# A change to a kernel

A Trainium2 kernel in raw Bass. Each change is traced through the code before it is run; then its result is given, and at the end why.

## The inputs

From the reference program:

~~~python
kernel_name = 'mk_metaformer_d1_conv_nhwc256_r4_55d271'
~~~

The reference program's inputs, by name, type and shape:

~~~text
x: float32 [1, 16, 128, 64]
L0_conv_ln_g: float32 [64]
L0_conv_ln_b: float32 [64]
L0_conv_Wq: float32 [64, 128]
L0_conv_Wkv: float32 [64, 256]
L0_conv_Wg: float32 [64, 128]
L0_conv_bg: float32 [128]
L0_conv_Wo: float32 [128, 64]
L0_conv_bo: float32 [64]
L0_ffn_Wr: float32 [64, 8]
L0_ffn_br: float32 [8]
L0_ffn_W1: float32 [8, 64, 128]
L0_ffn_b1: float32 [8, 128]
L0_ffn_W2: float32 [8, 128, 64]
L0_ffn_b2: float32 [8, 64]
L0_ffn_gamma: float32 [64]
L0_ffn_beta: float32 [64]
~~~

## The kernel

This version passes the check below. Parts that the changes do not touch are left out, as marked.

~~~python
from contextlib import ExitStack
import concourse.bass as bass
from concourse import mybir
F32 = mybir.dt.float32
F16 = mybir.dt.float16
U32 = mybir.dt.uint32
ALU = mybir.AluOpType
ACT = mybir.ActivationFunctionType
AX = mybir.AxisListType.X
ROWS, TOK, DIM = 16, 128, 64
HEADS, HD = 8, 16
INNER = HEADS * HD
EXPERTS, HID = 8, 128
TOKENS = ROWS * TOK
CHUNK = 4
CHUNKS = ROWS // CHUNK
EPS_OUTER, EPS_LN = 1e-6, 1e-5
CAPACITY = float(-(-TOKENS * 5 // (4 * EXPERTS)))
WSCALE = 64.0
SLOT, STACK = HD, 4 * HD
SHIFT = 3 * HD
QK = HEADS * STACK
STACKS = 2 * QK
VCOLS = 32
V_BUFS = 6
STEPS = ROWS + 9
S1_LATE, Q_LATE, U_LATE, GATED_LATE, OUT_LATE = 2, 3, 4, 5, 6
GROUPS = ((0, 2), (2, 4), (4, 8), (8, 12), (12, 16))
GROUP_LOAD = (0, 0, 1, 2, 2)
LOADS = ((0, 4), (4, 8), (8, 16))
CHUNK_LOAD = (0, 1, 2, 2)
MOMENTS_AT, CENTER_AT, SCALE_AT = (0, 0, 0, 1, 2), (0, 0, 0, 2, 3), (0, 0, 1, 3, 4)
SPLIT_AT, TRANSPOSE_AT = (0, 0, 2, 4, 6), (0, 1, 3, 5, 7)
V_BG, V_BO, V_GAMMA, V_BETA, V_ALL = 0, 128, 192, 256, 320
W_COLS = 4 * INNER
WARM_START, WARM_NORM, WARM_ROUTING = 4, 1, 5
def group_of(s):
    return next(g for g, (first, end) in enumerate(GROUPS) if first <= s < end)
def metaformer_kernel(nc, x, w, vectors, columns, w1, w2, b2, out):
    x_d = x.rearrange("p (s d) -> p s d", d=DIM)
    out_d = out.rearrange("p (s d) -> p s d", d=DIM)
    ctx = ExitStack()
    with ctx:
        def sb(name, shape, dt=F32):
            return ctx.enter_context(nc.sbuf_tensor(name, shape, dt))
        def sem(name):
            return ctx.enter_context(nc.semaphore(name))
# ... lines 48 to 65 left out
        ident = sb("ident", [128, 128])
        ident16 = sb("ident16", [128, 128], F16)
        ones = sb("ones", [128, 128])
        table_warm = sb("table_warm", [TOK, 1])
        neg_half = sb("neg_half", [TOK, ROWS])
        w_hi = sb("w_hi", [2 * DIM, 4 * INNER], F16)
        w_lo = sb("w_lo", [2 * DIM, 4 * INNER], F16)
        stats = sb("stats", [TOK, ROWS, 6])
# ... lines 74 to 83 left out
        q2_t = sb("q2_t", [128, 2, 4, TOK], F16)
# ... lines 85 to 92 left out
        og_t = sb("og_t", [INNER, 2, TOK])
# ... lines 94 to 96 left out
        tn = sb("tn", [TOK, ROWS, DIM])
        tn_split = sb("tn_split", [TOK, ROWS, 2, DIM], F16)
        tn_t = sb("tn_t", [2 * DIM, ROWS, TOK], F16)
        tc = sb("tc", [TOK, ROWS, DIM])
        t_beta = sb("t_beta", [TOK, ROWS, DIM])
# ... lines 102 to 114 left out
        b2_sel = sb("b2_sel", [TOK, DIM])
        w1_sel = sb("w1_sel", [2 * DIM, 2, 2, HID], F16)
        w2_sel = sb("w2_sel", [HID, 2, DIM])
        b1_sel = sb("b1_sel", [HID, 2])
# ... lines 119 to 125 left out
        zn = sb("zn", [TOK, ROWS, DIM])
        zg = sb("zg", [TOK, ROWS, DIM])
        res = sb("res", [TOK, ROWS, DIM])
        B_PROJ, B_TURN, B_S1, B_S2, B_U, B_UT = 0, 1, 2, 4, 6, 7
        single = {b: ctx.enter_context(nc.psum_tensor(f"bank{b}", [128, 512], F32)) for b in (B_PROJ, B_TURN)}
        pairs = {b: ctx.enter_context(nc.psum_tensor(f"banks{b}", [128, 1024], F32)) for b in (B_S1, B_S2)}
        single.update({b: ctx.enter_context(nc.psum_tensor(f"bank{b}", [128, 512], F32)) for b in (B_U, B_UT)})
        bank = [single[i][:, :] if i in single else pairs[i // 2 * 2][:, i % 2 * 512:i % 2 * 512 + 512] for i in range(8)]
        proj_p = bank[B_PROJ][:, :]
        w_p = bank[B_S2][:, :]
        ogt_p = bank[B_TURN][:, 0:TOK]
        tq2_p = bank[B_UT][:, 256:512].bitcast(F16).rearrange("c (p t) -> c p t", p=4)
        s1_p = [bank[B_S1 + a][:, :].rearrange("q (p k) -> q p k", p=4) for a in range(2)]
        s2_p = [bank[B_S2 + a][:, :].rearrange("k (p q) -> k p q", p=4) for a in range(2)]
        s1_both_p = pairs[B_S1][:, :].rearrange("q (a p k) -> q a p k", a=2, p=4)
        s2_both_p = pairs[B_S2][:, :].rearrange("k (a p q) -> k a p q", a=2, p=4)
        u_p = bank[B_U][:, 0:2 * TOK].rearrange("c (a q) -> c a q", a=2)
        ut_p = bank[B_UT][:, 0:2 * TOK].rearrange("q (h c) -> q h c", h=HEADS)
        y_p = bank[B_U][:, 2 * TOK:2 * TOK + DIM]
        x_tp_p = bank[B_TURN][:, 128:384].bitcast(F16).rearrange("c (s t) -> c s t", s=CHUNK)
        tn_tp_p = [bank[B_S1 + c][:, 0:256].bitcast(F16).rearrange("c (s t) -> c s t", s=CHUNK)
                   for c in range(CHUNKS)]
        mean_p = bank[B_TURN][0:DIM, 0:1]
        logits_p = bank[B_PROJ][0:1, 0:EXPERTS]
        shares_p = bank[7][:, 0:2]
        z_p = [bank[c][:, 0:CHUNK * DIM].rearrange("t (s d) -> t s d", s=CHUNK) for c in range(CHUNKS)]
        ld = {n: sem(f"loaded_{n}") for n in ("x0", "x1", "x2", "w", "vectors", "columns", "w1", "w2", "b2")}
        pool_order = sem("pool_order")
        dve_order = sem("dve_order")
        consts = sem("consts")
        ident_ok = sem("ident_ok")
        buffers_ok = sem("buffers_ok")
        fold_ok, w_folded, w_hi_ok, w_lo_ok = sem("fold_ok"), sem("w_folded"), sem("w_hi_ok"), sem("w_lo_ok")
        w1_hi_ok, w1_lo_ok = sem("w1_hi_ok"), sem("w1_lo_ok")
        mv_ok, rstd_ok, centered_ok, xn_ok = sem("mv_ok"), sem("rstd_ok"), sem("centered_ok"), sem("xn_ok")
        x_hi_ok, x_split_ok, x_tp, x_t_ok = sem("x_hi_ok"), sem("x_split_ok"), sem("x_tp"), sem("x_t_ok")
        x_bo_ok = sem("x_bo_ok")
        stats2_ok, mv2_ok, rstd2_ok, tn_ok = sem("stats2_ok"), sem("mv2_ok"), sem("rstd2_ok"), sem("tn_ok")
        tc_ok = sem("tc_ok")
        tn_hi_ok, tn_split_ok, tn_tp, tn_t_ok = sem("tn_hi_ok"), sem("tn_split_ok"), sem("tn_tp"), sem("tn_t_ok")
        proj_done, qkg_ok, proj_copied = sem("proj_done"), sem("qkg_ok"), sem("proj_copied")
        split_ok, gate_ok, tanh_done = sem("split_ok"), sem("gate_ok"), sem("tanh_done")
        stack_turned = [sem("stack_turned_even"), sem("stack_turned_odd")]
        s1_done, max_done = sem("s1_done"), sem("max_done")
        tq2_done, tq2_copied = sem("tq2_done"), sem("tq2_copied")
        s2_done, exp_done = sem("s2_done"), sem("exp_done")
        pv_done, u_copied, ut_done, ut_read = sem("pv_done"), sem("u_copied"), sem("ut_done"), sem("ut_read")
        og_ok, ogt_done, ogt_copied = sem("og_ok"), sem("ogt_done"), sem("ogt_copied")
        wo_done, t_ok = sem("wo_done"), sem("t_ok")
        mean_done, mean_ok, logits_done = sem("mean_done"), sem("mean_ok"), sem("logits_done")
        r_max, r_exp, top_i_ok = sem("r_max"), sem("r_exp"), sem("top_i_ok")
# ... lines 177 to 186 left out
        WIDE = [TOK, CHUNK, DIM]
        def live(s):
            return 0 <= s < ROWS
        def stack_slots(b, q_slot, k_slot):
            return bass.AP(stack, b * STACKS + q_slot * SLOT,
                           [[4 * STACKS, TOK], [QK + (k_slot - q_slot) * SLOT, 2], [STACK, HEADS], [1, HD]])
        def stack_twice(b):
            return bass.AP(stack, b * STACKS, [[4 * STACKS, TOK], [QK + SLOT, 2], [STACK, HEADS], [SLOT, 2], [1, HD]])
        def pair(b, which, p):
            first = which * QK + 2 * STACK * p
            return stack[:, b, first:first + 2 * STACK]
        @block.sync
        def _(sp):
            def load_x(n):
                r = slice(*LOADS[n])
                sp.dma_start(x_all[:, r, :], x_d[:, r, :]).then_inc(ld[f"x{n}"], 16)
            load_x(0)
            sp.wait_ge(ld["x0"], 16)
            load_x(1)
            load_x(2)
            sp.dma_start(columns_in[:, :], columns).then_inc(ld["columns"], 16)
            sp.dma_start(w1_in[:, :, :], w1.rearrange("d (e f) -> d e f", e=EXPERTS)).then_inc(ld["w1"], 16)
            sp.dma_start(w2_in[:, :, :], w2.rearrange("f (e d) -> f e d", e=EXPERTS)).then_inc(ld["w2"], 16)
            sp.dma_start(b2_b[:, :, :], b2.unsqueeze(0).broadcast_to([TOK, EXPERTS, DIM])).then_inc(ld["b2"], 16)
            def turn_stacks(s):
                sp.wait_ge(split_ok, s + 1)
                if s >= 2:
                    sp.wait_ge(stack_turned[s % 2], 16 * (s // 2))
                if s >= 4:
                    sp.wait_ge(s2_done, s - 3)
                sp.dma_start(qk_t[:, s % 4].rearrange("c a p t -> c (a p) t"), stack[:, s % 4, :],
                             transpose=True).then_inc(stack_turned[s % 2], 16)
            sp.wait_ge(buffers_ok, 1)
            for s in range(ROWS):
                turn_stacks(s)
            for c in range(CHUNKS - 1):
                r = slice(c * CHUNK, (c + 1) * CHUNK)
                sp.wait_ge(res_ok[c], 1)
                sp.dma_start(out_d[:, r, :], res[:, r, :]).then_inc(stored, 16)
            sp.wait_ge(stored, 16 * CHUNKS)
        @block.scalar
        def _(act):
            act.dma_start(w_in[:, :], w).then_inc(ld["w"], 16)
            act.wait_ge(consts, 2)
            nc.scalar.activation(table_warm[:, :], neg_half[:, 0:1], ACT.Exp)
            act.dma_start(vectors_b[:, :], vectors.broadcast_to([TOK, V_ALL])).then_inc(ld["vectors"], 16)
            def high_x(c):
                r = slice(*GROUPS[c])
                act.wait_ge(xn_ok, c + 1)
                nc.scalar.activation(x_split[:, r, 0, :], xn[:, r, :], ACT.Identity, bias=ones[:, 0:1]).then_inc(x_hi_ok, 1)
            def copy_x_t(c):
                act.wait_ge(x_tp, c + 1)
                first, end = GROUPS[c]
                nc.scalar.activation(x_t[:, first:end, :], x_tp_p[:, 0:end - first, :], ACT.Copy).then_inc(x_t_ok, 1)
            def projections(s):
                b = s % 4
                act.wait_ge(proj_done, s + 1)
                if s >= 4:
                    act.wait_ge(split_ok, s - 3)
                    act.wait_ge(gate_ok, s - 3)
                    act.wait_ge(tq2_done, s - 3)
                qk = proj_p[:, 0:2 * INNER].rearrange("t (a h c) -> t a h c", a=2, h=HEADS)
                nc.scalar.activation(stack_twice(b), qk.unsqueeze(3).broadcast_to([TOK, 2, HEADS, 2, HD]), ACT.Copy,
                                     scale=1 / WSCALE)
                nc.scalar.activation(qkg[:, b, :], proj_p[:, 0:3 * INNER], ACT.Copy,
                                     scale=1 / WSCALE).then_inc(qkg_ok, 1)
                if s >= V_BUFS:
                    act.wait_ge(pv_done, s - V_BUFS + 1)
                nc.scalar.activation(v_aug[:, s % V_BUFS, :, 0:HD],
                                     proj_p[:, 3 * INNER:4 * INNER].rearrange("t (h c) -> t h c", h=HEADS),
                                     ACT.Copy, scale=1 / WSCALE).then_inc(proj_copied, 1)
            def gates(s):
                b = s % 4
                act.wait_ge(gate_ok, s + 2)
                if s >= 4:
                    act.wait_ge(ut_read, s - 2)
                nc.scalar.activation(th[:, b:b + 2, :], gate[:, b:b + 2, :], ACT.Tanh, scale=0.5).then_inc(tanh_done, 1)
            def probabilities(s):
                act.wait_ge(s2_done, s + 1)
                if s >= 2:
                    act.wait_ge(pv_done, s - 1)
                nc.scalar.activation(prob[:, s % 2], s2_both_p, ACT.Exp, scale=HD ** -0.5).then_inc(exp_done, 1)
            def outputs(s):
                b = s % 2
                act.wait_ge(pv_done, s + 1)
                if s >= 2:
                    act.wait_ge(ut_done, s - 1)
                nc.scalar.activation(u_sb[:, b], u_p, ACT.Copy).then_inc(u_copied, 1)
            def gated(s):
                b = s % 2
                act.wait_ge(ogt_done, s + 1)
                if s >= 2:
                    act.wait_ge(wo_done, s - 1)
                nc.scalar.activation(og_t[:, b, :], ogt_p, ACT.Copy).then_inc(ogt_copied, 1)
            def high_t(c):
                r = slice(c * CHUNK, (c + 1) * CHUNK)
                act.wait_ge(tn_ok, c + 1)
                nc.scalar.activation(tn_split[:, r, 0, :], tn[:, r, :], ACT.Copy).then_inc(tn_hi_ok, 1)
            def copy_tn_t(c):
                act.wait_ge(tn_tp, c + 1)
                nc.scalar.activation(tn_t[:, c * CHUNK:(c + 1) * CHUNK, :], tn_tp_p[c], ACT.Copy).then_inc(tn_t_ok, 1)
            high_x(0)
            act.wait_ge(w_folded, 1)
            nc.scalar.activation(w_hi[:, :], w_p, ACT.Copy, scale=WSCALE).then_inc(w_hi_ok, 1)
            copy_x_t(0)
            for t in range(STEPS):
                for c in range(1, len(GROUPS)):
                    if t == SPLIT_AT[c]:
                        high_x(c)
                for c in range(1, len(GROUPS)):
                    if t == TRANSPOSE_AT[c]:
                        copy_x_t(c)
                if t == 15:
                    high_t(0)
                if t == 19:
                    high_t(1)
                if live(t):
                    projections(t)
                if live(t - U_LATE):
                    outputs(t - U_LATE)
                if live(t - GATED_LATE):
                    gated(t - GATED_LATE)
                if live(t - 2) and t % 2 == 0:
                    gates(t - 2)
                if live(t - Q_LATE):
                    probabilities(t - Q_LATE)
            copy_tn_t(0)
            copy_tn_t(1)
            high_t(2)
            def exponentials(n, src, width):
                act.wait_ge(r_max, n + 1)
                nc.scalar.activation(soft[0:1, n, 0:width], src, ACT.Exp, bias=soft_max[0:1, n:n + 1],
                                     accum_out=soft_sum[0:1, n:n + 1]).then_inc(r_exp, 1)
            high_t(3)
# ... lines 321 to 325 left out
            nc.scalar.activation(table_warm[:, :], neg_half[:, 0:1], ACT.Gelu)
            act.wait_ge(b1_sel_ok, 2)
            for c in range(CHUNKS):
                for j in range(2):
                    n = 2 * c + j
                    act.wait_ge(fc1_done, n + 1)
                    nc.scalar.activation(hid[:, j, c * 512:(c + 1) * 512], bank[n][:, :], ACT.Gelu,
                                         bias=b1_sel[:, j:j + 1], scale=1 / WSCALE).then_inc(gelu_done, 1)
            for c in range(CHUNKS - 1):
                if c < 2:
                    act.wait_ge(zg_pool_ok, c + 1)
                else:
                    act.wait_ge(zg_ok, 1)
                act.wait_ge(rstd3_ok, c + 1)
                for s in range(c * CHUNK, (c + 1) * CHUNK):
                    last = nc.scalar.activation(zn[:, s, :], zg[:, s, :], ACT.Copy, scale=rstd3[:, s:s + 1])
                last.then_inc(zn_ok, 1)
            r = slice((CHUNKS - 1) * CHUNK, ROWS)
            act.wait_ge(res_ok[CHUNKS - 1], 1)
            act.dma_start(out_d[:, r, :], res[:, r, :]).then_inc(stored, 16)
        @block.vector
        def _(dve):
            order = [0]
            def then_next(instruction):
                order[0] += 1
                instruction.then_inc(dve_order, 1)
                dve.wait_ge(dve_order, order[0])
            nc.vector.memset(ones[:, :], 1.0).then_inc(consts, 1)
            nc.vector.memset(neg_half[:, :], -0.5).then_inc(consts, 1)
            def wide(c):
                first, end = GROUPS[c]
                return slice(first, end), [TOK, end - first, DIM]
            def moments(c):
                rows = range(*GROUPS[c])
                dve.wait_ge(ld[f"x{GROUP_LOAD[c]}"], 16)
                for s in rows:
                    last = nc.vector.bn_stats(stats[:, s, :], x_all[:, s, :])
                then_next(last)
                for s in rows:
                    last = nc.vector.bn_aggr(mv[:, s, :], stats[:, s, :])
                last.then_inc(mv_ok, 1)
            def center_x(c):
                r, shape = wide(c)
                dve.wait_ge(mv_ok, c + 1)
                nc.vector.tensor_tensor(xn[:, r, :], x_all[:, r, :], mv[:, r, 0:1].broadcast_to(shape),
                                        ALU.subtract).then_inc(centered_ok, 1)
            def scale_x(c):
                r, shape = wide(c)
                dve.wait_ge(centered_ok, c + 1)
                dve.wait_ge(rstd_ok, c + 1)
                nc.vector.tensor_tensor(xn[:, r, :], xn[:, r, :], rstd[:, r].unsqueeze(2).broadcast_to(shape),
                                        ALU.mult).then_inc(xn_ok, 1)
            def low_x(c):
                r, _ = wide(c)
                dve.wait_ge(xn_ok, c + 1)
                dve.wait_ge(x_hi_ok, c + 1)
                nc.vector.scalar_tensor_tensor(out=x_split[:, r, 1, :], in0=xn[:, r, :], scalar=1.0, in1=x_split[:, r, 0, :],
                                               op0=ALU.add, op1=ALU.subtract).then_inc(x_split_ok, 1)
            def fold_norm():
                dve.wait_ge(ld["w"], 16)
                then_next(nc.vector.tensor_scalar(gain[:, :], ln_b, ln_g, 1.0 / DIM, ALU.subtract, ALU.mult))
                dve.wait_ge(ident_ok, 1)
                nc.vector.tensor_scalar(fold[:, :, :], ident[0:DIM, 0:DIM].unsqueeze(1).broadcast_to([DIM, 2, DIM]),
                                        ln_g, gain[:, 0:1], ALU.mult, ALU.add).then_inc(fold_ok, 1)
            def maxima(s):
                b = s % 4
                dve.wait_ge(s1_done, s + 1)
                q = stack[:, b, 0:QK].rearrange("t (p a c) -> t a p c", p=4, a=2)
                nc.vector.tensor_reduce(q[:, :, :, SHIFT], s1_both_p, AX, ALU.max, negate=True).then_inc(max_done, 1)
            def copy_q(s):
                b = s % 2
                dve.wait_ge(tq2_done, s + 1)
                if s >= 2:
                    dve.wait_ge(s2_done, s - 1)
                nc.vector.tensor_copy(q2_t[:, b], tq2_p).then_inc(tq2_copied, 1)
            def gate_outputs(s):
                b = s % 4
                dve.wait_ge(ut_done, s + 1)
                dve.wait_ge(tanh_done, s // 2 + 1)
                if s >= 4:
                    dve.wait_ge(og_ok, s - 3)
                nc.vector.reciprocal(rden[:, b, :], ut_p[:, :, HD])
                nc.vector.scalar_tensor_tensor(out=og1[:, b, :].rearrange("t (h c) -> t h c", h=HEADS),
                                               in0=th[:, b, :].rearrange("t (h c) -> t h c", h=HEADS), scalar=1.0,
                                               in1=ut_p[:, :, 0:HD], op0=ALU.add, op1=ALU.mult).then_inc(ut_read, 1)
            def residual(s):
                dve.wait_ge(wo_done, s + 1)
                dve.wait_ge(x_bo_ok, s // CHUNK + 1)
                nc.vector.tensor_tensor(t_all[:, s, :], y_p, x_bo[:, s, :], ALU.add).then_inc(t_ok, 1)
            def row_stats(s):
                dve.wait_ge(t_ok, s + 1)
                nc.vector.bn_stats(stats2[:, s, :], t_all[:, s, :]).then_inc(stats2_ok, 1)
            def row_moments(s):
                dve.wait_ge(stats2_ok, s + 1)
                nc.vector.bn_aggr(mv2[:, s, :], stats2[:, s, :]).then_inc(mv2_ok, 1)
            def norm_t(c):
                r = slice(c * CHUNK, (c + 1) * CHUNK)
                dve.wait_ge(mv2_ok, (c + 1) * CHUNK)
                nc.vector.tensor_tensor(tc[:, r, :], t_all[:, r, :], mv2[:, r, 0:1].broadcast_to(WIDE),
                                        ALU.subtract).then_inc(tc_ok, 1)
                dve.wait_ge(tc_ok, c + 1)
                dve.wait_ge(rstd2_ok, c + 1)
                nc.vector.tensor_tensor(tn[:, r, :], tc[:, r, :], rstd2[:, r].unsqueeze(2).broadcast_to(WIDE),
                                        ALU.mult).then_inc(tn_ok, 1)
            moments(0)
            center_x(0)
            fold_norm()
            scale_x(0)
            moments(1)
            low_x(0)
            center_x(1)
            dve.wait_ge(w_hi_ok, 1)
            nc.vector.scalar_tensor_tensor(out=w_lo[:, :], in0=w_p, scalar=WSCALE, in1=w_hi[:, :],
                                           op0=ALU.mult, op1=ALU.subtract).then_inc(w_lo_ok, 1)
            scale_x(1)
            for t in range(STEPS):
                for c in range(1, len(GROUPS)):
                    if t == SPLIT_AT[c]:
                        low_x(c)
                for c in range(2, len(GROUPS)):
                    if t == SCALE_AT[c]:
                        scale_x(c)
                for c in range(2, len(GROUPS)):
                    if t == MOMENTS_AT[c]:
                        moments(c)
                for c in range(2, len(GROUPS)):
                    if t == CENTER_AT[c]:
                        center_x(c)
                if t == 1:
                    dve.wait_ge(buffers_ok, 1)
                if live(t - S1_LATE):
                    maxima(t - S1_LATE)
                if live(t - U_LATE):
                    gate_outputs(t - U_LATE)
                if live(t - OUT_LATE):
                    residual(t - OUT_LATE)
                if live(t - S1_LATE):
                    copy_q(t - S1_LATE)
                if live(t - OUT_LATE - 1):
                    row_stats(t - OUT_LATE - 1)
                if live(t - OUT_LATE - 2):
                    row_moments(t - OUT_LATE - 2)
            norm_t(2)
            norm_t(3)
            dve.wait_ge(mean_done, 1)
            nc.vector.tensor_scalar(mean_col[:, :], mean_p, 1.0 / TOKENS, None, ALU.mult).then_inc(mean_ok, 1)
            dve.wait_ge(logits_done, 1)
            nc.vector.tensor_reduce(soft_max[0:1, 0:1], logits_p, AX, ALU.max, negate=True).then_inc(r_max, 1)
            dve.wait_ge(r_exp, 1)
            then_next(nc.vector.reciprocal(soft_inv[0:1, 0:1], soft_sum[0:1, 0:1]))
            then_next(nc.vector.tensor_scalar(capped[0:1, :], soft[0:1, 0, :], soft_inv[0:1, 0:1], CAPACITY / TOKENS,
                                              ALU.mult, ALU.min))
            nc.vector.tensor_reduce(soft_max[0:1, 1:2], capped[0:1, :], AX, ALU.max, negate=True).then_inc(r_max, 1)
            dve.wait_ge(r_exp, 2)
            then_next(nc.vector.reciprocal(soft_inv[0:1, 1:2], soft_sum[0:1, 1:2]))
# ... lines 481 to 503 left out
            def add_z(c):
                r = slice(c * CHUNK, (c + 1) * CHUNK)
                dve.wait_ge(fc2_done, c + 1)
                dve.wait_ge(tn_b2_ok, c + 1)
                nc.vector.tensor_tensor(z[:, r, :], z_p[c], tn_b2[:, r, :], ALU.add).then_inc(z_ok, 1)
            def stats_z(c):
                dve.wait_ge(z_ok, c + 1)
                for s in range(c * CHUNK, (c + 1) * CHUNK):
                    last = nc.vector.bn_stats(stats3[:, s, :], z[:, s, :])
                last.then_inc(stats3_ok, 1)
            def moments_z(c):
                dve.wait_ge(stats3_ok, c + 1)
                for s in range(c * CHUNK, (c + 1) * CHUNK):
                    last = nc.vector.bn_aggr(mv3[:, s, :], stats3[:, s, :])
                last.then_inc(mv3_ok, 1)
            def center_z(c):
                r = slice(c * CHUNK, (c + 1) * CHUNK)
                dve.wait_ge(mv3_ok, c + 1)
                nc.vector.tensor_tensor(zc[:, r, :], z[:, r, :], mv3[:, r, 0:1].broadcast_to(WIDE), ALU.subtract).then_inc(zc_ok, 1)
            def weight_z(c):
                r = slice(c * CHUNK, (c + 1) * CHUNK)
                dve.wait_ge(zc_ok, c + 1)
                dve.wait_ge(ld["vectors"], 16)
                nc.vector.tensor_tensor(zg[:, r, :], zc[:, r, :], gamma_b.unsqueeze(1).broadcast_to(WIDE),
                                        ALU.mult).then_inc(zg_ok, 1)
# ... lines 529 to 549 left out
        def _(pool):
            order = [0]
            def then_next(instruction):
                order[0] += 1
                instruction.then_inc(pool_order, 1)
                pool.wait_ge(pool_order, order[0])
            def power(c, mv_, rstd_, scale, eps, rstd_sem):
                r = slice(*c)
                then_next(nc.gpsimd.tensor_scalar(rstd_[:, r], mv_[:, r, 1], scale, eps, ALU.mult, ALU.add))
                nc.gpsimd.tensor_tensor(rstd_[:, r], rstd_[:, r], neg_half[:, r], ALU.pow).then_inc(rstd_sem, 1)
            def power_x(c):
                pool.wait_ge(mv_ok, c + 1)
                power(GROUPS[c], mv, rstd, 1.0 + EPS_LN, EPS_LN * EPS_OUTER, rstd_ok)
            def add_bo(c):
                r = slice(c * CHUNK, (c + 1) * CHUNK)
                pool.wait_ge(ld[f"x{CHUNK_LOAD[c]}"], 16)
                pool.wait_ge(ld["vectors"], 16)
                nc.gpsimd.tensor_tensor(x_bo[:, r, :], x_all[:, r, :], bo_b.unsqueeze(1).broadcast_to(WIDE),
                                        ALU.add).then_inc(x_bo_ok, 1)
            def power_t(c):
                pool.wait_ge(mv2_ok, (c + 1) * CHUNK)
                power((c * CHUNK, (c + 1) * CHUNK), mv2, rstd2, 1.0, EPS_LN, rstd2_ok)
            def center_t(c):
                r = slice(c * CHUNK, (c + 1) * CHUNK)
                pool.wait_ge(mv2_ok, (c + 1) * CHUNK)
                nc.gpsimd.tensor_tensor(tc[:, r, :], t_all[:, r, :], mv2[:, r, 0:1].broadcast_to(WIDE),
                                        ALU.subtract).then_inc(tc_ok, 1)
            def scale_t(c):
                r = slice(c * CHUNK, (c + 1) * CHUNK)
                pool.wait_ge(tc_ok, c + 1)
                pool.wait_ge(rstd2_ok, c + 1)
                nc.gpsimd.tensor_tensor(tn[:, r, :], tc[:, r, :], rstd2[:, r].unsqueeze(2).broadcast_to(WIDE),
                                        ALU.mult).then_inc(tn_ok, 1)
            def low_t(c):
                r = slice(c * CHUNK, (c + 1) * CHUNK)
                pool.wait_ge(tn_ok, c + 1)
                pool.wait_ge(tn_hi_ok, c + 1)
                nc.gpsimd.tensor_tensor(tn_split[:, r, 1, :], tn[:, r, :], tn_split[:, r, 0, :], ALU.subtract).then_inc(tn_split_ok, 1)
            def add_beta(c):
                r = slice(c * CHUNK, (c + 1) * CHUNK)
                pool.wait_ge(ld["vectors"], 16)
                pool.wait_ge(t_ok, (c + 1) * CHUNK)
                nc.gpsimd.tensor_tensor(t_beta[:, r, :], t_all[:, r, :], beta_b.unsqueeze(1).broadcast_to(WIDE),
                                        ALU.add).then_inc(t_beta_ok, 1)
            def gate_input(s):
                b = s % 4
                pool.wait_ge(qkg_ok, s + 1)
                if s >= 4:
                    pool.wait_ge(tanh_done, (s - 4) // 2 + 1)
                nc.gpsimd.tensor_tensor(gate[:, b, :], qkg[:, b, 2 * INNER:3 * INNER], bg_b, ALU.add).then_inc(gate_ok, 1)
            def low(s):
                b = s % 4
                pool.wait_ge(qkg_ok, s + 1)
                nc.gpsimd.tensor_tensor(stack_slots(b, 2, 0),
                                        qkg[:, b, 0:2 * INNER].rearrange("t (a h c) -> t a h c", a=2, h=HEADS),
                                        stack_slots(b, 0, 1), ALU.subtract).then_inc(split_ok, 1)
            def divide(s):
                b = s % 4
                pool.wait_ge(ut_read, s + 1)
                if s >= 4:
                    pool.wait_ge(ogt_done, s - 3)
                nc.gpsimd.tensor_tensor(og[:, b, :].rearrange("t (h c) -> t h c", h=HEADS),
                                        og1[:, b, :].rearrange("t (h c) -> t h c", h=HEADS),
                                        rden[:, b, :].unsqueeze(2).broadcast_to([TOK, HEADS, HD]),
                                        ALU.mult).then_inc(og_ok, 1)
            pool.wait_ge(consts, 2)
            nc.gpsimd.affine_select(out=ident[:, :], in_=ones[:, :], compare_op=ALU.is_equal, fill=0.0, base=0,
                                    pattern=[[-1, 128]], channel_multiplier=1).then_inc(ident_ok, 1)
            pool.wait_ge(ident_ok, 1)
            nc.gpsimd.tensor_copy(ident16[:, :], ident[:, :]).then_inc(ident_ok, 1)
            for first in (0, QK):
                v = stack[:, :, first:first + QK].rearrange("t b (h c) -> t b h c", c=STACK)
# ... lines 622 to 625 left out
            then_next(nc.gpsimd.memset(v_aug[:, :, :, HD], 2.0))
            pool.sem_inc(buffers_ok, 1)
            power_x(0)
            power_x(1)
            for t in range(STEPS):
                if t in (3, 6, 8, 10):
                    add_bo((3, 6, 8, 10).index(t))
                for c in range(2):
# ... lines 634 to 637 left out
                    if t == 14 + 4 * c:
                        scale_t(c)
                    if t == 15 + 4 * c:
                        low_t(c)
                if live(t):
                    low(t)
                    if t == 0:
                        pool.wait_ge(ld["vectors"], 16)
                    gate_input(t)
                for c in range(2, len(GROUPS)):
                    if t == MOMENTS_AT[c]:
                        power_x(c)
                if live(t - U_LATE):
                    divide(t - U_LATE)
            power_t(2)
            power_t(3)
            low_t(2)
            low_t(3)
            for c in range(CHUNKS):
                add_beta(c)
            pool.wait_ge(top_i_ok, 1)
            expert = [pool.value_load(top_i[0:1, j:j + 1], min_val=0, max_val=EXPERTS - 1) for j in range(2)]
            pool.wait_ge(ld["columns"], 16)
            for j in range(2):
                nc.gpsimd.tensor_copy(b1_sel[:, j:j + 1], b1_t[:, bass.ds(expert[j], 1)]).then_inc(b1_sel_ok, 1)
            pool.wait_ge(ld["b2"], 16)
# ... lines 664 to 675 left out
            for c in range(CHUNKS):
                pool.wait_ge(mv3_ok, c + 1)
                power((c * CHUNK, (c + 1) * CHUNK), mv3, rstd3, 1.0, EPS_LN, rstd3_ok)
                if c < 2:
                    r = slice(c * CHUNK, (c + 1) * CHUNK)
                    pool.wait_ge(zc_ok, c + 1)
                    pool.wait_ge(ld["vectors"], 16)
                    nc.gpsimd.tensor_tensor(zg[:, r, :], zc[:, r, :], gamma_b.unsqueeze(1).broadcast_to(WIDE),
                                            ALU.mult).then_inc(zg_pool_ok, 1)
                if 0 < c < CHUNKS - 1:
                    r = slice((c - 1) * CHUNK, c * CHUNK)
                    pool.wait_ge(zn_ok, c)
                    nc.gpsimd.tensor_tensor(res[:, r, :], zn[:, r, :], t_beta[:, r, :], ALU.add).then_inc(res_ok[c - 1], 1)
        @block.tensor
        def _(pe):
            def transpose_x(c):
                pe.wait_ge(x_split_ok, c + 1)
                if c > 0:
                    pe.wait_ge(x_t_ok, c)
                if TRANSPOSE_AT[c] > GATED_LATE:
                    pe.wait_ge(ogt_copied, TRANSPOSE_AT[c] - GATED_LATE)
                first, end = GROUPS[c]
                for i in range(end - first):
                    last = nc.tensor.transpose(x_tp_p[:, i, :], x_split[:, first + i].rearrange("t l d -> t (l d)"),
                                               ident16[:, :])
                last.then_inc(x_tp, 1)
            def project(s):
                pe.wait_ge(x_t_ok, group_of(s) + 1)
                if s > 0:
                    pe.wait_ge(proj_copied, s)
                if s == 0:
                    pe.wait_ge(w_hi_ok, 1)
                nc.tensor.matmul(proj_p, x_t[:, s, :], w_hi[:, :], start=True, stop=False)
                if s == 0:
                    pe.wait_ge(w_lo_ok, 1)
                nc.tensor.matmul(proj_p, x_t[:, s, :], w_lo[:, :], start=False, stop=True).then_inc(proj_done, 1)
            def scores(s):
                b = s % 4
                pe.wait_ge(stack_turned[s % 2], 16 * (s // 2 + 1))
                if s > 0:
                    pe.wait_ge(max_done, s)
                for p in range(4):
                    for a in range(2):
                        r = slice(64 * a, 64 * a + SHIFT)
                        last = nc.tensor.matmul(s1_p[a][:, p, :], qk_t[r, b, 0, p, :], qk_t[r, b, 1, p, :],
                                                start=True, stop=True)
                last.then_inc(s1_done, 1)
            def transpose_q(s):
                b = s % 4
                pe.wait_ge(max_done, s + 1)
                if s > 0:
                    pe.wait_ge(tq2_copied, s)
                if s > 1:
                    pe.wait_ge(ut_read, s - 1)
                for p in range(4):
                    last = nc.tensor.transpose(tq2_p[:, p, :], pair(b, 0, p), ident16[:, :])
                last.then_inc(tq2_done, 1)
            def shifted_scores(s):
                b = s % 2
                pe.wait_ge(tq2_copied, s + 1)
                if s > 0:
                    pe.wait_ge(exp_done, s)
                for p in range(4):
                    for a in range(2):
                        r = slice(64 * a, 64 * a + STACK)
                        last = nc.tensor.matmul(s2_p[a][:, p, :], qk_t[r, s % 4, 1, p, :], q2_t[r, b, p, :],
                                                start=True, stop=True)
                last.then_inc(s2_done, 1)
            def values(s):
                b = s % V_BUFS
                pe.wait_ge(exp_done, s + 1)
                pe.wait_ge(proj_copied, s + 1)
                if s > 0:
                    pe.wait_ge(u_copied, s)
                if s > 2:
                    pe.wait_ge(t_ok, s - 2)
                for a in range(2):
                    for p in range(4):
                        last = nc.tensor.matmul(u_p[32 * p:32 * p + 32, a, :], v_aug[:, b, 2 * p + a, :],
                                                prob[:, s % 2, a, p, :], start=True, stop=True)
                last.then_inc(pv_done, 1)
            def transpose_outputs(s):
                pe.wait_ge(u_copied, s + 1)
                pe.wait_ge(tq2_copied, min(s + 2, ROWS))
                if s == ROWS - 1:
                    pe.wait_ge(ut_read, s)
                for a in range(2):
                    last = nc.tensor.transpose(ut_p.rearrange("q (p a) c -> q p a c", a=2)[:, :, a, :],
                                               u_sb[:, s % 2, a, :], ident[:, :])
                last.then_inc(ut_done, 1)
            def transpose_gated(s):
                pe.wait_ge(og_ok, s + 1)
                pe.wait_ge(x_t_ok, sum(at <= s + GATED_LATE for at in TRANSPOSE_AT))
                if s > 0:
                    pe.wait_ge(ogt_copied, s)
                nc.tensor.transpose(ogt_p, og[:, s % 4, :], ident[:, :]).then_inc(ogt_done, 1)
            def project_out(s):
                if s == 0:
                    pe.wait_ge(ld["columns"], 16)
                pe.wait_ge(ogt_copied, s + 1)
                pe.wait_ge(u_copied, min(s + 3, ROWS))
                if s > 0:
                    pe.wait_ge(t_ok, s)
                nc.tensor.matmul(y_p, og_t[:, s % 2, :], wo, start=True, stop=True).then_inc(wo_done, 1)
            def sum_tokens(c):
                pe.wait_ge(tc_ok, c + 1)
                pe.wait_ge(rstd2_ok, c + 1)
                for s in range(c * CHUNK, (c + 1) * CHUNK):
                    last = nc.tensor.matmul(mean_p, tc[:, s, :], rstd2[:, s:s + 1], start=s == 0, stop=s == ROWS - 1)
                if c == CHUNKS - 1:
                    last.then_inc(mean_done, 1)
            def transpose_tn(c):
                pe.wait_ge(tn_split_ok, c + 1)
                if c < 2:
                    pe.wait_ge(max_done, ROWS)
                else:
                    pe.wait_ge(exp_done, ROWS)
                for i in range(CHUNK):
                    last = nc.tensor.transpose(tn_tp_p[c][:, i, :],
                                               tn_split[:, c * CHUNK + i].rearrange("t l d -> t (l d)"), ident16[:, :])
                last.then_inc(tn_tp, 1)
            def stay_warm(target, columns, count):
                with pe.Fori(0, count):
                    for _ in range(4):
                        nc.tensor.matmul(target, ident16[:, :], columns, start=True, stop=True)
            def filler(count):
                for _ in range(count):
                    nc.tensor.matmul(bank[B_S2 + 1][:, 0:256], ident16[:, :], ones[:, :].bitcast(F16), start=True, stop=True)
            pe.wait_ge(ident_ok, 2)
            stay_warm(bank[B_S1][:, 0:256], ones[:, :].bitcast(F16), WARM_START)
            pe.wait_ge(fold_ok, 1)
            nc.tensor.matmul(w_p, fold[:, :, :].rearrange("d a c -> d (a c)"), w_in[:, 0:W_COLS], start=True,
                             stop=True).then_inc(w_folded, 1)
            transpose_x(0)
            def between_last_rows():
                pe.wait_ge(proj_copied, ROWS)
                stay_warm(bank[B_PROJ][:, 0:256], ones[:, :].bitcast(F16), 1)
            for t in range(STEPS):
                if t == 1:
                    pe.wait_ge(buffers_ok, 1)
                for c in range(1, len(GROUPS)):
                    if t == TRANSPOSE_AT[c]:
                        transpose_x(c)
                for _ in range({19: 1, 20: 2, 21: 1}.get(t, 0)):
                    between_last_rows()
                if t == 20:
                    transpose_tn(0)
                    transpose_tn(1)
                if t == 1:
                    filler(8)
                if live(t):
                    project(t)
                if t <= 2:
                    filler(6)
                if live(t - Q_LATE):
                    transpose_q(t - Q_LATE)
                if live(t - S1_LATE):
                    scores(t - S1_LATE)
                if live(t - U_LATE):
                    values(t - U_LATE)
                if live(t - GATED_LATE):
                    transpose_gated(t - GATED_LATE)
                if live(t - Q_LATE):
                    shifted_scores(t - Q_LATE)
                if live(t - U_LATE):
                    transpose_outputs(t - U_LATE)
                if live(t - OUT_LATE):
                    project_out(t - OUT_LATE)
            pe.wait_ge(ld["columns"], 16)
            nc.tensor.matmul(logits_p, ones[0:1, 0:1], br_row, start=True, stop=False)
            for c in range(CHUNKS):
                sum_tokens(c)
                if c == CHUNKS - 2:
                    pe.wait_ge(t_ok, ROWS)
                    stay_warm(bank[B_U][:, 0:256], ones[:, :].bitcast(F16), WARM_NORM)
            pe.wait_ge(mean_ok, 1)
            nc.tensor.matmul(logits_p, mean_col[:, :], wr, start=False, stop=True).then_inc(logits_done, 1)
            transpose_tn(2)
            transpose_tn(3)
            stay_warm(bank[B_U][:, 0:256], ones[:, :].bitcast(F16), WARM_ROUTING)
            def fc1(c):
                pe.wait_ge(tn_t_ok, c + 1)
                for j in range(2):
# ... lines 859 to 863 left out
                    for part in range(2):
                        if c == 0:
                            pe.wait_ge(w1_lo_ok if part else w1_hi_ok, j + 1)
                        last = nc.tensor.matmul(bank[n][:, :], w1_sel[:, j, part, :],
                                                tn_t[:, c * CHUNK:(c + 1) * CHUNK, :].rearrange("c s t -> c (s t)"),
                                                start=part == 0, stop=part == 1)
                    last.then_inc(fc1_done, 1)
            def fc2(c):
                pe.wait_ge(gelu_done, 2 * c + 2)
                pe.wait_ge(w2_sel_ok, 2)
                for i in range(CHUNK):
                    s = c * CHUNK + i
                    for j in range(2):
                        last = nc.tensor.matmul(z_p[c][:, i, :], hid[:, j, s * TOK:(s + 1) * TOK], w2_sel[:, j, :],
                                                start=j == 0, stop=j == 1)
                last.then_inc(fc2_done, 1)
            fc1(0)
            pe.wait_ge(shares_ok, 1)
            nc.tensor.matmul(shares_p, ones[0:1, :], shares[0:1, :], start=True, stop=True).then_inc(shares_done, 1)
            fc1(1)
            for c in range(CHUNKS):
# ... lines 885 to 887 left out
def kernel(**inputs):
# ... lines 889 to 899 left out
    laid_out = {
# ... lines 901 to 906 left out
        "w1": _np.tile(a["L0_ffn_W1"].transpose(1, 0, 2).reshape(DIM, EXPERTS * HID), (2, 1)),
# ... lines 908 to 912 left out
    for name, value in laid_out.items():
        value = _np.ascontiguousarray(value)
        arrays[f"in_{name}"] = value
        args.append(nc.dram_tensor(f"in_{name}", value.shape, _mybir.dt.from_np(value.dtype), kind="ExternalInput").ap())
    args.append(nc.dram_tensor("out_0", (TOK, ROWS * DIM), _mybir.dt.float32, kind="ExternalOutput").ap())
# ... lines 918 to 921 left out
~~~

## The check

Each version is built for the chip and then run in the instruction-level simulator with its race detector on. The run must end, and the outputs must be finite and agree with the reference within bounds. A version can fail by a data race, a semaphore race, a deadlock, NaN or inf, wrong values, a read of memory that it has not written, or a refusal by the build. The simulator fills memory that was never written with NaN and refuses most reads of bytes that still belong to an earlier tile.

## Change 1, to the kernel above

~~~diff
--- before.py
+++ after.py
@@ -24,7 +24,9 @@
 VCOLS = 32
 V_BUFS = 6
 STEPS = ROWS + 9
+Q_FREE = 13
 S1_LATE, Q_LATE, U_LATE, GATED_LATE, OUT_LATE = 2, 3, 4, 5, 6
+UT_LATE = 4
 GROUPS = ((0, 2), (2, 4), (4, 8), (8, 12), (12, 16))
 GROUP_LOAD = (0, 0, 1, 2, 2)
 LOADS = ((0, 4), (4, 8), (8, 16))
@@ -135,6 +137,7 @@
         w_p = bank[B_S2][:, :]
         ogt_p = bank[B_TURN][:, 0:TOK]
         tq2_p = bank[B_UT][:, 256:512].bitcast(F16).rearrange("c (p t) -> c p t", p=4)
+        tq2_free_p = bank[B_PROJ][:, 0:256].bitcast(F16).rearrange("c (p t) -> c p t", p=4)
         s1_p = [bank[B_S1 + a][:, :].rearrange("q (p k) -> q p k", p=4) for a in range(2)]
         s2_p = [bank[B_S2 + a][:, :].rearrange("k (p q) -> k p q", p=4) for a in range(2)]
         s1_both_p = pairs[B_S1][:, :].rearrange("q (a p k) -> q a p k", a=2, p=4)
@@ -272,12 +275,6 @@
                 if s >= 2:
                     act.wait_ge(ut_done, s - 1)
                 nc.scalar.activation(u_sb[:, b], u_p, ACT.Copy).then_inc(u_copied, 1)
-            def gated(s):
-                b = s % 2
-                act.wait_ge(ogt_done, s + 1)
-                if s >= 2:
-                    act.wait_ge(wo_done, s - 1)
-                nc.scalar.activation(og_t[:, b, :], ogt_p, ACT.Copy).then_inc(ogt_copied, 1)
             def high_t(c):
                 r = slice(c * CHUNK, (c + 1) * CHUNK)
                 act.wait_ge(tn_ok, c + 1)
@@ -304,8 +301,6 @@
                     projections(t)
                 if live(t - U_LATE):
                     outputs(t - U_LATE)
-                if live(t - GATED_LATE):
-                    gated(t - GATED_LATE)
                 if live(t - 2) and t % 2 == 0:
                     gates(t - 2)
                 if live(t - Q_LATE):
@@ -397,7 +392,13 @@
                 dve.wait_ge(tq2_done, s + 1)
                 if s >= 2:
                     dve.wait_ge(s2_done, s - 1)
-                nc.vector.tensor_copy(q2_t[:, b], tq2_p).then_inc(tq2_copied, 1)
+                nc.vector.tensor_copy(q2_t[:, b], tq2_free_p if s >= Q_FREE else tq2_p).then_inc(tq2_copied, 1)
+            def gated(s):
+                b = s % 2
+                dve.wait_ge(ogt_done, s + 1)
+                if s >= 2:
+                    dve.wait_ge(wo_done, s - 1)
+                nc.vector.tensor_copy(og_t[:, b, :], ogt_p).then_inc(ogt_copied, 1)
             def gate_outputs(s):
                 b = s % 4
                 dve.wait_ge(ut_done, s + 1)
@@ -439,6 +440,8 @@
                                            op0=ALU.mult, op1=ALU.subtract).then_inc(w_lo_ok, 1)
             scale_x(1)
             for t in range(STEPS):
+                if t == 1:
+                    dve.wait_ge(buffers_ok, 1)
                 for c in range(1, len(GROUPS)):
                     if t == SPLIT_AT[c]:
                         low_x(c)
@@ -451,12 +454,12 @@
                 for c in range(2, len(GROUPS)):
                     if t == CENTER_AT[c]:
                         center_x(c)
-                if t == 1:
-                    dve.wait_ge(buffers_ok, 1)
                 if live(t - S1_LATE):
                     maxima(t - S1_LATE)
-                if live(t - U_LATE):
-                    gate_outputs(t - U_LATE)
+                if live(t - GATED_LATE):
+                    gated(t - GATED_LATE)
+                if live(t - UT_LATE):
+                    gate_outputs(t - UT_LATE)
                 if live(t - OUT_LATE):
                     residual(t - OUT_LATE)
                 if live(t - S1_LATE):
@@ -647,8 +650,8 @@
                 for c in range(2, len(GROUPS)):
                     if t == MOMENTS_AT[c]:
                         power_x(c)
-                if live(t - U_LATE):
-                    divide(t - U_LATE)
+                if live(t - UT_LATE):
+                    divide(t - UT_LATE)
             power_t(2)
             power_t(3)
             low_t(2)
@@ -688,12 +691,15 @@
                     nc.gpsimd.tensor_tensor(res[:, r, :], zn[:, r, :], t_beta[:, r, :], ALU.add).then_inc(res_ok[c - 1], 1)
         @block.tensor
         def _(pe):
+            issued = {"x": 0, "u": 0, "y": 0, "turned": 0, "gated": 0, "q": 0}
+            def drained(name, signal):
+                if issued[name] > 0:
+                    pe.wait_ge(signal, issued[name])
             def transpose_x(c):
                 pe.wait_ge(x_split_ok, c + 1)
-                if c > 0:
-                    pe.wait_ge(x_t_ok, c)
-                if TRANSPOSE_AT[c] > GATED_LATE:
-                    pe.wait_ge(ogt_copied, TRANSPOSE_AT[c] - GATED_LATE)
+                drained("x", x_t_ok)
+                drained("gated", ogt_copied)
+                issued["x"] += 1
                 first, end = GROUPS[c]
                 for i in range(end - first):
                     last = nc.tensor.transpose(x_tp_p[:, i, :], x_split[:, first + i].rearrange("t l d -> t (l d)"),
@@ -723,12 +729,14 @@
             def transpose_q(s):
                 b = s % 4
                 pe.wait_ge(max_done, s + 1)
-                if s > 0:
-                    pe.wait_ge(tq2_copied, s)
-                if s > 1:
-                    pe.wait_ge(ut_read, s - 1)
+                drained("q", tq2_copied)
+                if s < Q_FREE:
+                    drained("turned", ut_read)
+                elif s == Q_FREE:
+                    pe.wait_ge(proj_copied, ROWS)
+                issued["q"] += 1
                 for p in range(4):
-                    last = nc.tensor.transpose(tq2_p[:, p, :], pair(b, 0, p), ident16[:, :])
+                    last = nc.tensor.transpose((tq2_free_p if s >= Q_FREE else tq2_p)[:, p, :], pair(b, 0, p), ident16[:, :])
                 last.then_inc(tq2_done, 1)
             def shifted_scores(s):
                 b = s % 2
@@ -745,10 +753,9 @@
                 b = s % V_BUFS
                 pe.wait_ge(exp_done, s + 1)
                 pe.wait_ge(proj_copied, s + 1)
-                if s > 0:
-                    pe.wait_ge(u_copied, s)
-                if s > 2:
-                    pe.wait_ge(t_ok, s - 2)
+                drained("u", u_copied)
+                drained("y", t_ok)
+                issued["u"] += 1
                 for a in range(2):
                     for p in range(4):
                         last = nc.tensor.matmul(u_p[32 * p:32 * p + 32, a, :], v_aug[:, b, 2 * p + a, :],
@@ -756,26 +763,26 @@
                 last.then_inc(pv_done, 1)
             def transpose_outputs(s):
                 pe.wait_ge(u_copied, s + 1)
-                pe.wait_ge(tq2_copied, min(s + 2, ROWS))
-                if s == ROWS - 1:
-                    pe.wait_ge(ut_read, s)
+                drained("turned", ut_read)
+                drained("q", tq2_copied)
+                issued["turned"] += 1
                 for a in range(2):
                     last = nc.tensor.transpose(ut_p.rearrange("q (p a) c -> q p a c", a=2)[:, :, a, :],
                                                u_sb[:, s % 2, a, :], ident[:, :])
                 last.then_inc(ut_done, 1)
             def transpose_gated(s):
                 pe.wait_ge(og_ok, s + 1)
-                pe.wait_ge(x_t_ok, sum(at <= s + GATED_LATE for at in TRANSPOSE_AT))
-                if s > 0:
-                    pe.wait_ge(ogt_copied, s)
+                drained("gated", ogt_copied)
+                drained("x", x_t_ok)
+                issued["gated"] += 1
                 nc.tensor.transpose(ogt_p, og[:, s % 4, :], ident[:, :]).then_inc(ogt_done, 1)
             def project_out(s):
                 if s == 0:
                     pe.wait_ge(ld["columns"], 16)
                 pe.wait_ge(ogt_copied, s + 1)
-                pe.wait_ge(u_copied, min(s + 3, ROWS))
-                if s > 0:
-                    pe.wait_ge(t_ok, s)
+                drained("u", u_copied)
+                drained("y", t_ok)
+                issued["y"] += 1
                 nc.tensor.matmul(y_p, og_t[:, s % 2, :], wo, start=True, stop=True).then_inc(wo_done, 1)
             def sum_tokens(c):
                 pe.wait_ge(tc_ok, c + 1)
@@ -798,9 +805,9 @@
                 with pe.Fori(0, count):
                     for _ in range(4):
                         nc.tensor.matmul(target, ident16[:, :], columns, start=True, stop=True)
-            def filler(count):
+            def filler(count, target=B_S2):
                 for _ in range(count):
-                    nc.tensor.matmul(bank[B_S2 + 1][:, 0:256], ident16[:, :], ones[:, :].bitcast(F16), start=True, stop=True)
+                    nc.tensor.matmul(bank[target][:, 0:256], ident16[:, :], ones[:, :].bitcast(F16), start=True, stop=True)
             pe.wait_ge(ident_ok, 2)
             stay_warm(bank[B_S1][:, 0:256], ones[:, :].bitcast(F16), WARM_START)
             pe.wait_ge(fold_ok, 1)
@@ -808,7 +815,7 @@
                              stop=True).then_inc(w_folded, 1)
             transpose_x(0)
             def between_last_rows():
-                pe.wait_ge(proj_copied, ROWS)
+                pe.wait_ge(tq2_copied, ROWS)
                 stay_warm(bank[B_PROJ][:, 0:256], ones[:, :].bitcast(F16), 1)
             for t in range(STEPS):
                 if t == 1:
@@ -820,6 +827,7 @@
                     between_last_rows()
                 if t == 20:
                     transpose_tn(0)
+                if t == 20:
                     transpose_tn(1)
                 if t == 1:
                     filler(8)
@@ -827,6 +835,9 @@
                     project(t)
                 if t <= 2:
                     filler(6)
+                elif t <= 6:
+                    pe.wait_ge(max_done, t - S1_LATE)
+                    filler(4, B_S1)
                 if live(t - Q_LATE):
                     transpose_q(t - Q_LATE)
                 if live(t - S1_LATE):
@@ -837,8 +848,8 @@
                     transpose_gated(t - GATED_LATE)
                 if live(t - Q_LATE):
                     shifted_scores(t - Q_LATE)
-                if live(t - U_LATE):
-                    transpose_outputs(t - U_LATE)
+                if live(t - UT_LATE):
+                    transpose_outputs(t - UT_LATE)
                 if live(t - OUT_LATE):
                     project_out(t - OUT_LATE)
             pe.wait_ge(ld["columns"], 16)
~~~

### Trace

1. Hunks in order.
- New constants `Q_FREE = 13` and `UT_LATE = 4` (equal to `U_LATE`).
- New view `tq2_free_p`: bank 0, fp32 columns 0:256 as F16 `[128, 4, 128]`.
- `gated` leaves the scalar queue (two hunks) and joins the vector queue, copying `ogt_p` (bank 1) into `og_t` and incrementing `ogt_copied`.
- `copy_q` reads bank 0 for s >= 13.
- The vector wait on `buffers_ok` moves to the top of t == 1.
- Vector order becomes maxima, gated, gate_outputs, residual, copy_q. `divide` takes its lateness from `UT_LATE`.
- Tensor queue: `issued`/`drained` replace literal counts in `transpose_x`, `transpose_q`, `values`, `transpose_outputs`, `transpose_gated`, `project_out`.
- `filler` default goes from bank 5 to bank 4; new fillers into bank 2 at t = 3..6 after `max_done`.
- `between_last_rows` waits on `tq2_copied` instead of `proj_copied`.
- `transpose_tn(1)` sits under its own `if t == 20`.

2. Filler in bank 4. `w_p` is also bank 4 and is read by the scalar copy into `w_hi` and the vector op into `w_lo`. Can a filler overwrite it first? The first filler is at t = 0, after `project(0)`, which contains `pe.wait_ge(w_hi_ok, 1)` and `pe.wait_ge(w_lo_ok, 1)`. Both readers have finished. At t = 1 and 2 nothing else uses bank 4; `shifted_scores(0)` comes at t = 3 on the same queue, and the Trainium skill's PSUM page says matmuls start and complete in program order. Closed by the `w_lo_ok` wait.

3. Filler in bank 2, t = 3..6. The wait is `max_done >= t - 2`. At t = 3 only `scores(0)` has been issued, and value 1 means `maxima(0)` is done. At t = 6, `scores(0..3)` are issued, and value 4 covers `maxima(3)`. `scores(t-2)` follows the filler in the same step and overwrites with `start=True`. `maxima(t-3)` sits at vector step t-1 and needs only `scores(t-3)` from tensor step t-1, so no cycle arises. Exactly the issued count is waited for.

4. Counts of `drained`, middle trip t = 10. Tensor order: project(10), transpose_q(7), scores(8), values(6), transpose_gated(5), shifted_scores(7), transpose_outputs(6), project_out(4).
- `transpose_q(7)`: q = 7, turned = 6 (rows 0..5). The old literals were 7 and s-1 = 6.
- `values(6)`: u = 6, y = 4 (rows 0..3). Old: 6 and 4.
- `transpose_gated(5)`: gated = 5, x = 5. Old: 5 and 5.
- `transpose_outputs(6)`: q = 8, turned = 6. Old: s+2 = 8; the turned wait is new except for the last row.
- `project_out(4)`: u = 7, y = 4. Old: 7 and 4.
At t = 7, `transpose_x(4)` finds gated = 2; old: 7 - 5 = 2. First trips have a zero count and no wait, with nothing yet written to protect. Last trip t = 21: `project_out(15)` has u = 16, y = 15, matching the old minimum.

5. `gated` on the vector queue: does it introduce a cycle? Vector step t runs maxima(t-2), gated(t-5), gate_outputs(t-4), residual(t-6), copy_q(t-2).
- gated(t-5) needs `ogt_done` t-4, from transpose_gated(t-5) at tensor step t.
- Ahead of that, transpose_q(t-3) needs maxima(t-3) and gate_outputs(t-5); values(t-4) needs residual(t-7); transpose_gated needs gated(t-6). All belong to vector step t-1.
- copy_q(t-3), last in vector step t-1, needs only transpose_q(t-3) at tensor step t, whose vector needs precede that copy.
- transpose_outputs(t-4) needs copy_q(t-3) and scalar outputs(t-4), which needs values(t-4), earlier on the tensor queue.
- project_out(t-6) needs gated(t-6), step t-1.
- gated's `wo_done` s-1 = t-6 needs project_out(t-7), tensor step t-1.
- divide(t-5), Pool step t-1, needs gate_outputs(t-5), vector step t-1.
Every edge goes back a step or forward in queue order. No cycle.

6. `og_t` and bank 1. `og_t[:, b]` is rewritten only after `wo_done` s-1, which covers row s-2 in the same slot. The copy is fp32 PSUM to SBUF, legal for VectorE. Could the scalar read of `x_tp_p` meet the vector read of `ogt_p` in bank 1? The PSUM page says even two reads collide there. `transpose_x` waits for all issued ogt copies and `transpose_gated` for all issued x copies, so only one of the two has unread data at any time. `mean_p` comes after `project_out(15)`, which waits on `ogt_copied` 16. `ogt_copied` has one incrementing queue among the printed lines.

7. Bank 0 for q, rows 13..15. At t = 16, `transpose_q(13)` waits on `proj_copied` 16, the increment on the final v copy of row 15. Are the earlier two scalar reads of bank 0 also over? The scalar queue is strict FIFO by the skill's PSUM page, and the increment is on the last of three reads; `project` relies on this same count. `project(15)` ran at t = 15, so no later projection writes there. At rows 14 and 15, `drained("q")` waits for 14 and 15 copies. The view is fully written by four transposes, p = 0..3, before `tq2_done`; F16 transposes to contiguous, even runs that start on a 4-byte boundary land correctly by the PSUM page. Writer and reader switch on the same s >= 13.

8. Bank 7 around the switch. Last `tq2_p` use is row 12 at t = 15. `transpose_outputs(11)` in that step waits on `tq2_copied` 13. From t = 16 the transposes in bank 7 need only `ut_read`, drained each time. No vector read there overlaps a tensor write.

9. Bank 0 afterwards. `between_last_rows` first runs at t = 19; `transpose_q(15)` was at t = 18 and `tq2_copied` 16 comes from the vector copy it released. Then `stay_warm` and logits write bank 0 in order. `logits_p` uses `start=True` first. Closed by `pe.wait_ge(tq2_copied, ROWS)`.

10. Moved `buffers_ok`. Pool increments it before `power_x(0)`; the printed lines ahead of it wait on constants and ident only. The vector queue at t = 1 thus gets it without Pool needing vector step 1. The wait still precedes `maxima(0)` at t = 2.

11. Other places. `transpose_tn(0)` and `(1)` keep their order. `gate_outputs` and `divide` keep lateness 4, and their `og_ok`, `tanh_done` and `ogt_done` counts stand. fc1's bank waits are left out; its banks gain only tq2 readers, finished under step 9.

12. Forecast: no open fault remains. The riskiest new access is the row 13 transpose into bank 0 while scalar projections might still read it, closed by `pe.wait_ge(proj_copied, ROWS)`; next is the bank 4 filler, closed by `w_lo_ok`. The version should pass.

Verdict before the run: it passes the check (chance of passing: 90 in 100).

### Result

The version passed the check. It also gave the right result on a Trainium2 chip.

## Why change 1 passed

A near version failed with a data race:

~~~text
PsumBankConflict: PSUM bank conflict (core 0): PE WRITE(banks2) and the earlier Activation READ(banks2) both use PSUM bank 2, partitions 0-31, and nothing orders them: the earlier instruction is Activation instruction #105 and engine PE is only synchronized with Activation instructions through #104.
Prior Instruction I-383 : ACT Activation wait:S[tn_tp]>=1 out=[dt.float16@tn_t_set:[[2048, 128], [1, 512]]] in=[dt.float16@banks2_set:[[2048, 128], [1, 512]], 0, 1, 0] func=ActivationFunctionType.Copy  update:S[tn_t_ok]++1
[cut]
~~~

From that version to this one:

~~~diff
--- before.py
+++ after.py
@@ -816,6 +816,6 @@
             transpose_x(0)
             def between_last_rows():
-                pe.wait_ge(max_done, ROWS)
-                stay_warm(bank[B_S1][:, 0:256], ones[:, :].bitcast(F16), 1)
+                pe.wait_ge(tq2_copied, ROWS)
+                stay_warm(bank[B_PROJ][:, 0:256], ones[:, :].bitcast(F16), 1)
             for t in range(STEPS):
                 if t == 1:
~~~

The easiest place to break is the warm-up matmul in `between_last_rows`, called once at t = 19, twice at t = 20 and once at t = 21. The t = 21 call follows `transpose_tn(0)`, which fills bank 2 for the scalar read in `copy_tn_t(0)`.

In the near version the warm-up waited on `max_done` and wrote `bank[B_S1]`, bank 2. That count orders the `maxima` reads but not `copy_tn_t(0)`. The message names that read: `Activation wait:S[tn_tp]>=1` on `banks2`, with PE synchronized only through the preceding Activation instruction. The printed part of the message does not show the PE instruction. The diff changes only the warm-up, and of its calls only the one at t = 21 follows the transposes that the read waits for, so that call is the writer.

Here `stay_warm(bank[B_PROJ][:, 0:256], ...)` writes bank 0, and `pe.wait_ge(tq2_copied, ROWS)` covers the new last readers, the `copy_q` copies of rows 13 to 15. The scalar projection reads were ordered earlier by `pe.wait_ge(proj_copied, ROWS)` in `transpose_q(13)`.

The deciding rule, from the message and the Trainium skill's PSUM page, is that two engines touching one bank and partition quadrant must be ordered. The kernel before the change also warmed bank 0, guarded by `proj_copied`.

The trace in hindsight. The forecast was right. Step 9 decided it, with step 7 for the scalar reads of bank 0.

Step 5, "last in vector step t-1": false; `row_stats` and `row_moments` follow `copy_q`. Step 5 also says it "needs only transpose_q(t-3)": false; `copy_q(t-3)` also waits for `s2_done` t-4, that is `shifted_scores(t-5)` at tensor step t-2, so still no cycle. Its "Every edge goes back a step or forward in queue order" is false too: `copy_q(t-3)` in vector step t-1 waits for `transpose_q(t-3)` of tensor step t, a later step; that wait is safe because the vector needs of that transpose precede the copy.

Step 10, "wait on constants and ident only": false; `then_next` also waits on `pool_order`, which Pool itself raises.

Step 11, "its banks gain only tq2 readers": false; bank 1 gains the vector reads of `ogt_p` in `gated`. `project_out(15)` orders those by its wait for `ogt_copied` 16.

Step 10's stretch includes left-out Pool lines, and step 11's remark on fc1's banks rests on left-out lines. The pass settles both doubts for the simulator, and the chip run gave the right result.

To carry over. When a warm-up matmul is given another PSUM bank or another wait, list every reader of that bank up to the last call, including data that transposes put there between calls, and check that the waits cover the last of those readers on each engine.
